# A change to a kernel

A Trainium2 kernel in Tile. Each change is traced through the code before it is run; then its result is given, and at the end why.

## The reference

~~~python
import numpy as np
import jax
import jax.numpy as jnp
def _softmax(x, axis=-1):
    return jax.nn.softmax(x, axis=axis)
def _gelu(x):
    return jax.nn.gelu(x, approximate=True)
def _silu(x):
    return jax.nn.silu(x)
def _sigmoid(x):
    return jax.nn.sigmoid(x)
def _layernorm(x, axis=-1, eps=1e-05):
    m = jnp.mean(x, axis=axis, keepdims=True)
    v = jnp.var(x, axis=axis, keepdims=True)
    return (x - m) / jnp.sqrt(v + eps)
def _scatter_add(tgt, idx, src, axis=0):
    return tgt.at[idx].add(src)
def _segment_sum(src, seg, n):
    return jax.ops.segment_sum(src, seg, n)
kernel_name = 'mk_macaron_d1_jaxref_r8_032874'
def setup_inputs(seed: int=0):
    np.random.seed(seed)
    _w = jnp.asarray
    def _L0_attn_setup():
        import jax, jax.numpy as jnp
        import numpy as np
        BATCH, SEQ, D_MODEL, N_HEADS, D_HEAD = (2, 256, 256, 16, 128)
        ATTN_SCALE = np.sqrt(D_HEAD).astype(np.float32)
        IGNORE = jnp.float32(-100000.0)
        key = jax.random.key(seed)
        ks = jax.random.split(key, 5)
        init = 1.0 / np.sqrt(D_MODEL)
        return {'x': jax.random.normal(ks[0], (BATCH, SEQ, D_MODEL), jnp.float32), 'W_Q': jax.random.normal(ks[1], (N_HEADS, D_MODEL, D_HEAD), jnp.float32) * init, 'W_K': jax.random.normal(ks[2], (N_HEADS, D_MODEL, D_HEAD), jnp.float32) * init, 'W_V': jax.random.normal(ks[3], (N_HEADS, D_MODEL, D_HEAD), jnp.float32) * init, 'W_O': jax.random.normal(ks[4], (N_HEADS, D_HEAD, D_MODEL), jnp.float32) * init, 'b_Q': jnp.zeros((N_HEADS, D_HEAD), jnp.float32), 'b_K': jnp.zeros((N_HEADS, D_HEAD), jnp.float32), 'b_V': jnp.zeros((N_HEADS, D_HEAD), jnp.float32), 'b_O': jnp.zeros((D_MODEL,), jnp.float32)}
    _L0_attn_in = _L0_attn_setup()
    def _L0_ffn_setup():
        import jax, jax.numpy as jnp
        import numpy as np
        H = 256
        E = 8
        TOP_K = 2
        I_MOE = 176
        I_SH = 704
        BS, NT = (2, 64)
        key = jax.random.key(seed)
        ks = jax.random.split(key, 7)
        s = lambda d: (1.0 / np.sqrt(d)).astype(np.float32)
        return {'hidden_states': jax.random.normal(ks[0], (BS, NT, H), jnp.float32), 'gate_w': jax.random.normal(ks[1], (E, H), jnp.float32) * s(H), 'w1': jax.random.normal(ks[2], (E, 2 * I_MOE, H), jnp.float32) * s(H), 'w2': jax.random.normal(ks[3], (E, H, I_MOE), jnp.float32) * s(I_MOE), 'shared_gate_up_w': jax.random.normal(ks[4], (2 * I_SH, H), jnp.float32) * s(H), 'shared_down_w': jax.random.normal(ks[5], (H, I_SH), jnp.float32) * s(I_SH), 'shared_gate_w': jax.random.normal(ks[6], (1, H), jnp.float32) * s(H)}
    _L0_ffn_in = _L0_ffn_setup()
    _d = {'L0_attn_x': _L0_attn_in['x'], 'L0_attn_W_Q': _L0_attn_in['W_Q'], 'L0_attn_W_K': _L0_attn_in['W_K'], 'L0_attn_W_V': _L0_attn_in['W_V'], 'L0_attn_W_O': _L0_attn_in['W_O'], 'L0_attn_b_Q': _L0_attn_in['b_Q'], 'L0_attn_b_K': _L0_attn_in['b_K'], 'L0_attn_b_V': _L0_attn_in['b_V'], 'L0_attn_b_O': _L0_attn_in['b_O'], 'L0_ffn_gate_w': _L0_ffn_in['gate_w'], 'L0_ffn_w1': _L0_ffn_in['w1'], 'L0_ffn_w2': _L0_ffn_in['w2'], 'L0_ffn_shared_gate_up_w': _L0_ffn_in['shared_gate_up_w'], 'L0_ffn_shared_down_w': _L0_ffn_in['shared_down_w'], 'L0_ffn_shared_gate_w': _L0_ffn_in['shared_gate_w']}
    _x0 = _d['L0_attn_x']
    _d['L0_attn_x'] = jax.random.normal(jax.random.fold_in(jax.random.key(seed), 1), (4, 256, 256), dtype=_x0.dtype)
    del _x0
    return _d
def reference(L0_attn_x, L0_attn_W_Q, L0_attn_W_K, L0_attn_W_V, L0_attn_W_O, L0_attn_b_Q, L0_attn_b_K, L0_attn_b_V, L0_attn_b_O, L0_ffn_gate_w, L0_ffn_w1, L0_ffn_w2, L0_ffn_shared_gate_up_w, L0_ffn_shared_down_w, L0_ffn_shared_gate_w):
    def _L0_attn_ref(x, W_Q, W_K, W_V, W_O, b_Q, b_K, b_V, b_O):
        import jax, jax.numpy as jnp
        import numpy as np
        BATCH, SEQ, D_MODEL, N_HEADS, D_HEAD = (2, 256, 256, 16, 128)
        ATTN_SCALE = np.sqrt(D_HEAD).astype(np.float32)
        IGNORE = jnp.float32(-100000.0)
        q = jnp.einsum('bpd,hde->bphe', x, W_Q) + b_Q
        k = jnp.einsum('bpd,hde->bphe', x, W_K) + b_K
        v = jnp.einsum('bpd,hde->bphe', x, W_V) + b_V
        scores = jnp.einsum('bqhe,bkhe->bhqk', q, k) / ATTN_SCALE
        S = x.shape[1]
        causal = jnp.tril(jnp.ones((S, S), bool))
        scores = jnp.where(causal, scores, IGNORE)
        attn = jax.nn.softmax(scores, axis=-1)
        z = jnp.einsum('bkhe,bhqk->bqhe', v, attn)
        out = jnp.einsum('bqhe,hed->bqd', z, W_O) + b_O
        return out
    def _L0_ffn_ref(hidden_states, gate_w, w1, w2, shared_gate_up_w, shared_down_w, shared_gate_w):
        import jax, jax.numpy as jnp
        import numpy as np
        H = 256
        E = 8
        TOP_K = 2
        I_MOE = 176
        I_SH = 704
        BS, NT = (2, 64)
        bs, nt, h = hidden_states.shape
        x = hidden_states.reshape(-1, h)
        T = x.shape[0]
        gu = x @ shared_gate_up_w.T
        g, u = jnp.split(gu, 2, axis=-1)
        shared = jax.nn.silu(g) * u @ shared_down_w.T
        shared = jax.nn.sigmoid(x @ shared_gate_w.T) * shared
        logits = x @ gate_w.T
        probs = jax.nn.softmax(logits.astype(jnp.float32), axis=-1)
        top_w, top_i = jax.lax.top_k(probs, TOP_K)
        top_w = top_w / jnp.sum(top_w, axis=-1, keepdims=True)
        combine = jnp.zeros((T, E), top_w.dtype).at[jnp.arange(T)[:, None], top_i].set(top_w)
        gu_e = jnp.einsum('th,eih->tei', x, w1)
        ge, ue = jnp.split(gu_e, 2, axis=-1)
        he = jax.nn.silu(ge) * ue
        ye = jnp.einsum('tei,ehi->teh', he, w2)
        out = jnp.einsum('teh,te->th', ye, combine.astype(x.dtype)) + shared
        return out.reshape(bs, nt, h)
    x = L0_attn_x
    x = x + 0.5 * _L0_ffn_ref(_layernorm(x, axis=-1), L0_ffn_gate_w, L0_ffn_w1, L0_ffn_w2, L0_ffn_shared_gate_up_w, L0_ffn_shared_down_w, L0_ffn_shared_gate_w)
    x = x + _L0_attn_ref(_layernorm(x, axis=-1), L0_attn_W_Q, L0_attn_W_K, L0_attn_W_V, L0_attn_W_O, L0_attn_b_Q, L0_attn_b_K, L0_attn_b_V, L0_attn_b_O)
    x = x + 0.5 * _L0_ffn_ref(_layernorm(x, axis=-1), L0_ffn_gate_w, L0_ffn_w1, L0_ffn_w2, L0_ffn_shared_gate_up_w, L0_ffn_shared_down_w, L0_ffn_shared_gate_w)
    return x
_drawn_inputs = setup_inputs
def setup_inputs(seed=0):
    import zlib
    import numpy as np
    out = dict(_drawn_inputs(seed))
    spreads = {'L0_attn_b_Q': (0.0, 0.1),
     'L0_attn_b_K': (0.0, 0.1),
     'L0_attn_b_V': (0.0, 0.1),
     'L0_attn_b_O': (0.0, 0.1)}
    factors = {}
    for name, (base, spread) in spreads.items():
        noise = np.random.default_rng([zlib.crc32(name.encode()), seed]).standard_normal(out[name].shape)
        drawn = base * np.exp(spread * noise) if base else spread * noise
        out[name] = jnp.asarray(drawn.astype(out[name].dtype))
    for name, factor in factors.items():
        out[name] = (out[name] * factor).astype(out[name].dtype)
    return out
~~~

## The kernel

This version passes the check below. Parts that the changes do not touch are left out, as marked.

~~~python
import math
from contextlib import ExitStack
import concourse.bass as bass
import concourse.tile as tile
from concourse import mybir
from concourse.masks import make_identity
from concourse._compat import with_exitstack
F32 = mybir.dt.float32
F32R = mybir.dt.float32r
BF16 = mybir.dt.bfloat16
I32 = mybir.dt.int32
AF = mybir.ActivationFunctionType
ALU = mybir.AluOpType
AX = mybir.AxisListType
P = 128
B, S, D = 4, 256, 256
H, DH = 16, 128
E, IM, ISH = 8, 176, 704
NT = B * S // P
TPB = 4
NB = NT // TPB
TB = TPB * P
DC = D // P
GU = 2 * IM
REST = IM - P
HALF = 64
NSC = ISH // P
GH = 2
NG = H // GH
SLOT_TILES = 2 * NT + E - 1
NEG = -1.0e30
LN_EPS = 1e-5
SCALE = 1.0 / math.sqrt(DH)
CONSTS = {
    "ident": P, "before": P, "iota": P, "mask": 3 * P, "rank": NT * E, "thr": E * NT,
    "edge": SLOT_TILES + 1, "tok": 2 * NT,
}
@with_exitstack
def tile_macaron(
    ctx: ExitStack,
    tc: tile.TileContext,
    x,
    w_route,
    w_gu,
# ... lines 45 to 57 stand in the diff
):
    nc = tc.nc
    const = ctx.enter_context(tc.tile_pool(name="const", bufs=1))
    work = ctx.enter_context(tc.tile_pool(name="work", bufs=2))
    small = ctx.enter_context(tc.tile_pool(name="small", bufs=1))
    psum = ctx.enter_context(tc.tile_pool(name="psum", bufs=2, space=bass.MemoryType.PSUM))
    dram = ctx.enter_context(tc.tile_pool(name="dram", bufs=1, space=bass.MemoryType.DRAM))
    def ps_a(name):
        return psum.tile([P, 512], F32, tag="a", name=name, bufs=4)
# ... lines 67 to 70 left out
    normed = dram.tile([B * S, D], F32, name="normed")
    results = dram.tile([SLOT_TILES * P, D], F32, name="results")
    def keep(name, shape, dtype=F32):
        return const.tile(list(shape), dtype, tag=name, name=name)
# ... lines 75 to 88 left out
    def area(name, phase, size, dtype):
        return work.tile([P, size], dtype, tag=name, name=f"{name}_{phase}", bufs=1)
    def area_a(phase):
        t = area("area_a", phase, E * DC * GU, F32R)
        if phase != 2:
            m["w1lo"] = t.rearrange("p (e i) -> p e i", e=E)
            m["w1lo_flat"] = t
            return
        m["wqk0"] = [[carve(t, (q * 2 + i) * W, [DC, GH * DH]) for i in range(2)] for q in range(2)]
        m["wo"] = [carve(t, (4 + i) * W, [GH, D]) for i in range(2)]
        m["wv"] = [carve(t, (6 + i) * W, [DC, GH * DH]) for i in range(2)]
        m["z"] = [[carve(t, 8 * W + i * TB, [TB]) for i in range(2)]]
    def area_b(phase):
        t1 = area("area_b1", phase, 6 * TB, F32R)
# ... lines 103 to 110 left out
    def area_c(phase):
        t1 = area("area_c1", phase, 2688, F32 if phase == 2 else F32R)
        t2 = area("area_c2", phase, 1536, F32)
        if phase == 2:
            m["q"] = [carve(t1, b * TB, [TB]) for b in range(2)]
            m["k"] = [carve(t1, (2 + b) * TB, [TB]) for b in range(2)]
            m["aT"].append(carve(t1, 4 * TB, [3 * P]))
            m["s"] = [carve(t2, b * 3 * P, [3, P]) for b in range(4)]
            return
        m["xgT"] = [[carve(t1, (b * 2 + i) * D, [DC, P]) for i in range(2)] for b in range(3)]
        m["hT"] = [carve(t1, 1536 + b * 384, [2, P]) for b in range(3)]
        m["hL"] = [carve(t1, 1536 + b * 384 + 256, [P]) for b in range(3)]
        m["xg"] = [carve(t2, b * D, [D]) for b in range(4)]
        m["y"] = [carve(t2, 1024 + b * D, [D]) for b in range(2)]
        J = SLOT_TILES
        m["past"] = carve(t2, 0, [2 * NT, J + 1])
# ... lines 127 to 139 stand in the diff
        at += size
    ident = part["ident"]
    mask = part["mask"].rearrange("p (b k) -> p b k", k=P)
    rank = part["rank"].rearrange("p (t e) -> p t e", e=E)
    thr = part["thr"].rearrange("p (e j) -> p e j", e=E)
    tok = part["tok"].rearrange("p (i t) -> p i t", i=2)
    def split(raw, hi, lo, lo_eng=None):
        nc.scalar.copy(hi, raw)
        (lo_eng or nc.vector).tensor_tensor(lo, raw, hi, ALU.subtract)
    def staged(name, shape, src, queue):
        t = work.tile(shape, F32, tag="stage", name=name, bufs=3)
        queue.dma_start(t, src)
        return t
    half = keep("half", [P, TPB])
    nc.gpsimd.memset(half, -0.5)
# ... lines 155 to 185 stand in the diff
    nc.gpsimd.memset(ones, 1.0)
    hid = [keep(f"hid{i}", [P, 2 * P]) for i in range(2)]
    for t in hid:
# ... lines 189 to 237 stand in the diff
            nc.sync.dma_start(
                normed[blk * TB : (blk + 1) * TB, :].rearrange("(t p) d -> p t d", p=P), t
            )
    def turn(blk, n):
        pts = [ps_b(f"lnp_{n}_{blk}_{dc}") for dc in range(DC)]
        for dc in range(DC):
            for tt in range(TPB):
                nc.tensor.transpose(
                    pts[dc][:, tt * P : (tt + 1) * P], xn[n, blk][:, tt, dc * P : (dc + 1) * P], ident
                )
            nc.scalar.copy(xT[blk][0][:, dc, :], pts[dc])
            nc.vector.tensor_tensor(xT[blk][1][:, dc, :], pts[dc], xT[blk][0][:, dc, :], ALU.subtract)
    lg = {}
    lT = {}
    def stat(n, name, shape=(P, NT), dt=F32):
        return small.tile(list(shape), dt, tag=name, name=f"{name}_{n}")
    def logits(blk, n):
        pl = ps_b(f"pl_{n}_{blk}")
        for dc in range(DC):
            passes(pl, [w[:, dc, :] for w in wr], [t[:, dc, :] for t in xT[blk]], dc == 0, dc == DC - 1)
        lT[blk] = work.tile([P, TB], F32, tag="h", name=f"lT_{n}_{blk}")
        nc.vector.tensor_copy(lT[blk][: E + 1, :], pl[: E + 1, :])
    def logits_turn(blk, n):
        if blk == 0:
            lg[n] = stat(n, "lg", (P, NT, E + 1))
        pt = ps_b(f"plt_{n}_{blk}")
        for tt in range(TPB):
            nc.tensor.transpose(
                pt[:, tt * 16 : tt * 16 + E + 1], lT[blk][: E + 1, tt * P : (tt + 1) * P],
                ident[: E + 1, : E + 1],
            )
        nc.vector.tensor_copy(
            lg[n][:, blk * TPB : (blk + 1) * TPB, :],
            pt[:, : TPB * 16].rearrange("p (t e) -> p t e", e=16)[:, :, : E + 1],
        )
    def route(n):
        lo = lg[n][:, :, :E]
        oh = stat(n, "oh", (P, 2, NT, E))
        gates = stat(n, "gates", (P, 3, NT))
        def spread(t):
            return t.unsqueeze(2).to_broadcast([P, NT, E])
        def first_max(src, k, oh_k):
            m = stat(n, f"m{k}")
            nc.vector.tensor_reduce(m, src, AX.X, ALU.max)
            eq = stat(n, "eq", (P, NT, E))
            nc.vector.tensor_tensor(eq, src, spread(m), ALU.is_equal)
            nc.vector.tensor_mul(eq, eq, rank)
            r = stat(n, "r")
            nc.vector.tensor_reduce(r, eq, AX.X, ALU.max)
            nc.vector.tensor_tensor(oh_k, eq, spread(r), ALU.is_equal)
            return m
        m1 = first_max(lo, 1, oh[:, 0])
        rest = stat(n, "rest", (P, NT, E))
        nc.vector.scalar_tensor_tensor(rest, oh[:, 0], -3.0e38, lo, ALU.mult, ALU.add)
        m2 = first_max(rest, 2, oh[:, 1])
# ... lines 293 to 298 stand in the diff
            pr[:, : (NT + 1) * E], before, both.rearrange("p t e -> p (t e)"), start=True, stop=False
        )
        for t in range(NT):
            nc.tensor.matmul(
                pr[:, (t + 1) * E : (NT + 1) * E].rearrange("p (t e) -> p t e", e=E),
                ones,
                both[:, t : t + 1, :].to_broadcast([P, NT - t, E]),
                start=False,
                stop=t == NT - 1,
# ... lines 308 to 310 left out
        more = stat(n, "more", (P, E, NT))
        nc.vector.tensor_tensor(
            more, rk[:, NT, :].unsqueeze(2).to_broadcast([P, E, NT]), thr, ALU.is_gt
# ... lines 314 to 328 left out
        slot = stat(n, "slot", (P, 2 * NT))
        nc.vector.tensor_reduce(slot, atk.rearrange("p k t e -> p (k t) e"), AX.X, ALU.add)
        J = SLOT_TILES
        past = m["past"]
        nc.vector.tensor_tensor(
            past,
            slot.unsqueeze(2).to_broadcast([P, 2 * NT, J + 1]),
            part["edge"].unsqueeze(1).to_broadcast([P, 2 * NT, J + 1]),
            ALU.is_ge,
        )
        tiles = stat(n, "tiles", (P, 2 * NT))
        nc.vector.tensor_reduce(tiles, past, AX.X, ALU.add)
        place = stat(n, "place", (P, 2 * NT))
        nc.vector.scalar_tensor_tensor(place, tiles, -float(P), slot, ALU.mult, ALU.add)
        nc.vector.tensor_scalar(place, place, float(P), None, ALU.add)
        yield gates, None, None
        nc.vector.tensor_tensor(past[:, :, :J], past[:, :, :J], past[:, :, 1:], ALU.subtract)
        here = m["here"]
        for i in range(2):
            for k in range(2):
                ts = slice(k * NT, (k + 1) * NT)
                nc.vector.tensor_tensor(
# ... lines 351 to 363 stand in the diff
        yield gates, None, None
        pi = ps_b(f"pi_{n}")
# ... lines 366 to 372 stand in the diff
            nc.vector.tensor_reduce(
                token, pi[:, : 2 * J].rearrange("p (i j) -> p j i", i=2), AX.X, ALU.add
            )
        done = stat(n, "done", (1, J, E))
        nc.vector.tensor_scalar(end[0:1], end[0:1], float(P), None, ALU.mult)
        nc.vector.tensor_tensor(
            done, end[0:1].unsqueeze(1).to_broadcast([1, J, E]),
            part["edge"][0:1, :J].unsqueeze(2).to_broadcast([1, J, E]), ALU.is_le,
        )
        ex = stat(n, "ex", (1, J))
        nc.vector.tensor_reduce(ex, done, AX.X, ALU.add)
        expert = stat(n, "expert", (1, J), I32)
# ... lines 385 to 395 stand in the diff
            out=m["xg"][j % 4],
            out_offset=None,
            in_=normed[:, :],
            in_offset=bass.IndirectOffsetOnAxis(ap=token[:, j : j + 1], axis=0),
            bounds_check=B * S - 1,
            oob_is_err=True,
        )
    def expert_a(n, j):
        pt = ps_b(f"pxg_{n}_{j}")
        for dc in range(DC):
            nc.tensor.transpose(
                pt[:, dc * P : (dc + 1) * P], m["xg"][j % 4][:, dc * P : (dc + 1) * P], ident
            )
        pt3 = pt[:, :D].rearrange("p (c t) -> p c t", c=DC)
        t = m["xgT"][j % 3]
        nc.scalar.copy(t[0], pt3)
        nc.vector.tensor_tensor(t[1], pt3, t[0], ALU.subtract)
# ... lines 413 to 418 left out
        for dc in range(DC):
# ... lines 420 to 433 left out
    def expert_c(n, j):
# ... lines 435 to 440 left out
        nc.scalar.copy(t.rearrange("p c t -> p (c t)"), ph[:, : 2 * P])
        nc.vector.tensor_tensor(m["hL"][j % 3], ph[:, :P], t[:, 0, :], ALU.subtract)
        nc.vector.tensor_tensor(t[HALF:, 1, :], ph[HALF:, P : 2 * P], t[HALF:, 1, :], ALU.subtract)
    def expert_d(n, j):
        e = chosen[j]
        py = ps_a(f"py_{n}_{j}")
        at = [bass.ds(e * (2 * D) + c * D, D) for c in range(2)]
        t = m["hT"][j % 3]
        passes(py[:, :D], (t[:, 0, :], m["hL"][j % 3]), [w[:, at[0]] for w in w2f], True, False)
        for i in range(2):
            nc.tensor.matmul(py[:, :D], t[:, 1, :], w2f[i][:, at[1]], start=False, stop=i == 1)
# ... lines 452 to 472 stand in the diff
            nc.vector.scalar_tensor_tensor(
                xx, back[t, k], gates[:, k, t : t + 1], xx, ALU.mult, ALU.add
            )
    def shared_up(blk, n):
        xs = xT[blk]
        for i, c in enumerate((NSC, *range(NSC))):
            nm = f"{n}_{blk}_{c}"
            last = c == NSC
            ps = []
            for k in range(1 if last else 2):
                p = ps_a(f"psh_{nm}_{k}")
                for dc in range(DC):
                    passes(
                        p, [w[:, 2 * c + k, dc, :] for w in wsgu], [t[:, dc, :] for t in xs],
                        dc == 0, dc == DC - 1,
                    )
                ps.append(p)
                if k == 0 and not last:
                    yield
            h = work.tile([P, TB], F32, tag="h", name=f"h_{nm}")
            hi = m["hid"][0 if last else 2 * c + 1]
            if last:
                up = slice(HALF, P)
                nc.scalar.activation(h[up], ps[0][:HALF], AF.Silu)
                nc.vector.tensor_mul(h[up], h[up], ps[0][up])
                nc.vector.tensor_copy(hi[up], h[up])
                nc.scalar.copy(hi[:HALF], hi[up])
                nc.vector.tensor_tensor(hi[up], h[up], hi[up], ALU.subtract)
            else:
                nc.scalar.activation(h, ps[0], AF.Silu)
                nc.vector.tensor_mul(h, h, ps[1])
                split(h, hi, m["hid"][2 * c + 2])
            yield
    def shared_down(blk, n, tt, gates):
        cols = slice(tt * P, (tt + 1) * P)
        po = ps_c(f"pso_{n}_{blk}_{tt}")
        for i in range(2):
            nc.tensor.matmul(
                po[:, :D], m["hid"][0][:, cols], wsdown[i][:, NSC, :], start=i == 0, stop=False
            )
        for c in range(NSC):
            passes(
                po[:, :D], [t[:, cols] for t in m["hid"][2 * c + 1 : 2 * c + 3]],
                [w[:, c, :] for w in wsdown], False, c == NSC - 1,
            )
# ... lines 518 to 542 stand in the diff
    units = [(g, blk, j) for g in range(NG) for blk in range(NB) for j in range(GH)]
    def project(i, name):
        g, blk, j = units[i]
        h = g * GH + j
        w = m[f"wqk{g % 2}"]["qk".index(name)]
        pp = ps_a(f"p{name}_{blk}_{h}")
        for dc in range(DC):
            passes(
                pp, [t[:, dc, j * DH : (j + 1) * DH] for t in w], [t[:, dc, :] for t in xT[blk]],
                dc == 0, dc == DC - 1,
            )
        if name == "q":
            nc.scalar.activation(m["q"][i % 2], pp, AF.Identity, bias=bq[:, h : h + 1])
        else:
            nc.vector.tensor_scalar(m["k"][i % 2], pp, bk[:, h : h + 1], None, ALU.add)
    def values(i, b):
        g, blk, _ = units[i]
# ... lines 560 to 571 left out
    def scores(i, b):
        o = b * S
        nm = f"{i}_{b}"
# ... lines 575 to 610 left out
        g, blk, j = units[i]
# ... lines 612 to 623 left out
    def project_out(i, b):
        g, blk, _ = units[i]
# ... lines 626 to 635 left out
    def attention_step(i, extra=()):
        extra = dict(extra)
# ... lines 638 to 655 left out
                project_out(i - 2, b)
            elif j == 1 and nxt:
                values(nxt, b)
        others(0)
        turn_scores(i, 0)
        turn_scores(i, 1)
        do(3)
        others(1)
# ... lines 664 to 711 stand in the diff
                expert_c(n, j - 1)
            if j + 2 < J:
# ... lines 714 to 830 stand in the diff
    from concourse.bass_utils import run_bass_kernel_spmd
    a = {n.removeprefix("L0_"): np.asarray(v) for n, v in inputs.items()}
    w1 = a["ffn_w1"].transpose(2, 0, 1)
    w1 = w1.reshape(DC, P, E, GU).transpose(1, 2, 0, 3)
    sgu = a["ffn_shared_gate_up_w"]
    g, u = sgu[:ISH], sgu[ISH:]
    n = NSC * P
    chunks = np.stack([g[:n].reshape(NSC, P, D), u[:n].reshape(NSC, P, D)], axis=1)
# ... lines 839 to 858 stand in the diff
    consts = {
        "ident": np.eye(P),
        "before": row[:, None] < row[None, :],
        "iota": np.tile(row, (P, 1)),
        "mask": np.concatenate([NEG * (row[:, None] < row[None, :] - o) for o in (0, P, 0)], axis=1),
        "rank": np.tile(E - np.arange(E), (P, NT)),
        "thr": np.tile(P * np.arange(NT), (P, E)),
        "edge": np.tile(P * np.arange(SLOT_TILES + 1), (P, 1)),
        "tok": np.concatenate([row[:, None].repeat(NT, axis=1), np.tile(P * np.arange(NT), (P, 1))], axis=1),
    }
    arrays["consts"] = np.concatenate([consts[n] for n in CONSTS], axis=1).astype(np.float32)
    arrays = {f"in_{n}": np.ascontiguousarray(v) for n, v in arrays.items()}
# ... lines 871 to 880 left out
~~~

## The check

Each version is built for the chip and then run in the instruction-level simulator with its race detector on. The run must end, and the outputs must be finite and agree with the reference within bounds. A version can fail by a data race, a semaphore race, a deadlock, NaN or inf, wrong values, a read of memory that it has not written, or a refusal by the build. The simulator fills memory that was never written with NaN and refuses most reads of bytes that still belong to an earlier tile. Tile gives a tile its slot at its first write; tiles of one tag take their slots in the order in which the code first writes them, while other ready work may be reordered; a deadlock over slots is found when the kernel is built. The race detector takes semaphore waits and drains, with what follows from them, as order. Queue order serves between TensorE's matmuls and transposes, except in the row-tile case below; on another engine it does not order a compute instruction's write after an earlier compute instruction's read, whatever the distance. It also counts as data races, when nothing orders them, two engines on one PSUM bank and 32-partition quadrant, reads included; two matmuls from different row tiles of one tiling mode into one bank and quadrant; and two Pool instructions in which different Q7 cores both read or both write the same 16 partitions, the cores being counted from each operand's start partition. A wait on an engine's compute instruction covers its earlier compute instructions. Most reads of SBUF or PSUM bytes last written under another tensor's name are refused, padding included.

## Change 1, to the kernel above

~~~diff
--- before.py
+++ after.py
@@ -45,13 +45,8 @@
     w_down,
     w_sgu,
     w_sdown,
-    w_q,
-    w_k,
-    w_v,
-    w_o,
-    b_q,
-    b_k,
-    b_v,
+    w_heads,
+    b_qkv,
     b_o,
     consts,
     out,
@@ -127,13 +122,10 @@
         m["here"] = carve(t2, 2 * NT * (J + 1), [2, 2 * NT, J], BF16)
         m["at"] = carve(t2, 1024, [2, NT, E])
     xt = [keep(f"x{blk}", [P, TPB, D]) for blk in range(NB)]
-    def load_x(blk):
-        for tt in range(TPB):
-            t = blk * TPB + tt
-            nc.sync.dma_start(xt[blk][:, tt, :], x[t * P : (t + 1) * P, :])
-    load_x(0)
+    def load_x(blk, t0, t1):
+        rows = slice((blk * TPB + t0) * P, (blk * TPB + t1) * P)
+        nc.sync.dma_start(xt[blk][:, t0:t1, :], x[rows, :].rearrange("(t p) d -> p t d", p=P))
     cst = keep("cst", [P, sum(CONSTS.values())])
-    nc.sync.dma_start(cst, consts)
     part, at = {}, 0
     for name, size in CONSTS.items():
         part[name] = cst[:, at : at + size]
@@ -155,31 +147,19 @@
     wr = [keep(f"wr{i}", [P, DC, P], F32R) for i in range(2)]
     for i in range(2):
         nc.gpsimd.memset(wr[i].bitcast(F32), 0.0)
-    raw = staged("wr_raw", [P, DC, E + 1], w_route, nc.scalar)
-    split(raw, wr[0][:, :, : E + 1], wr[1][:, :, : E + 1])
+    def router_weights():
+        raw = staged("wr_raw", [P, DC, E + 1], w_route, nc.sync)
+        split(raw, wr[0][:, :, : E + 1], wr[1][:, :, : E + 1])
     wsgu = [keep(f"wsgu{i}", [P, 11, DC, P], F32R) for i in range(2)]
     def sgu_weights(c):
         n = slice(c, min(c + 2, 11))
-        raw = staged(f"sgu{c}", [P, n.stop - n.start, DC, P], w_sgu[:, n], nc.scalar)
+        raw = staged(f"sgu{c}", [P, n.stop - n.start, DC, P], w_sgu[:, n], nc.sync)
         split(raw, wsgu[0][:, n], wsgu[1][:, n])
     wsdown = [keep(f"wsdown{i}", [P, NSC + 1, D], F32R) for i in range(2)]
-    nc.gpsimd.memset(wsdown[1][HALF:, NSC, :].bitcast(F32), 0.0)
     def sdown_weights(c):
-        if c < NSC:
-            n = slice(c, min(c + 2, NSC))
-            raw = staged(
-                f"sdown{c}", [P, n.stop - c, D],
-                w_sdown[n.start * P : n.stop * P, :].rearrange("(c p) d -> p c d", p=P), nc.sync,
-            )
-            split(raw, wsdown[0][:, n], wsdown[1][:, n])
-            return
-        raw = work.tile([P, D], F32, tag="stage", name="sdown_half", bufs=3)
-        for i in range(2):
-            nc.sync.dma_start(raw[i * HALF : (i + 1) * HALF, :], w_sdown[NSC * P :, :])
-        nc.scalar.copy(wsdown[0][:, NSC, :], raw)
-        nc.vector.tensor_tensor(
-            wsdown[1][:HALF, NSC, :], raw[:HALF], wsdown[0][:HALF, NSC, :], ALU.subtract
-        )
+        n = slice(c, c + 2)
+        raw = staged(f"sdown{c}", [P, 2, D], w_sdown[:, n], nc.sync)
+        split(raw, wsdown[0][:, n], wsdown[1][:, n])
     one8 = keep("one8", [P, E])
     nc.gpsimd.memset(one8, 1.0)
     ones = keep("ones", [P, P], BF16)
@@ -189,49 +169,41 @@
         nc.gpsimd.memset(t[:, P:], 0.0)
     w1hi = keep("w1hi", [P, E, DC * GU], F32R)
     w2 = [keep(f"w2{i}", [P, E, 2, D], F32R) for i in range(2)]
-    for i in range(2):
-        nc.gpsimd.memset(w2[i][:, :, 1, :].bitcast(F32), 0.0)
     before = keep("before", [P, P], BF16)
     def gu_weights(n, e, lo_eng):
         raw = staged(f"w1_{n}_{e}", [P, DC * GU], w_gu[:, e, :], nc.sync)
         if n == 1:
             nc.scalar.copy(w1hi[:, e], raw)
         lo_eng.tensor_tensor(m["w1lo"][:, e], raw, w1hi[:, e], ALU.subtract)
-    def down_weights(e):
-        es = slice(e, e + 1)
-        raw = work.tile([P, 1, 2, D], F32, tag="stage", name=f"w2_{e}", bufs=3)
-        nc.sync.dma_start(raw[:, :, 0, :], w_down[es, :P, :].rearrange("e p d -> p e d"))
-        for i in range(2):
-            nc.sync.dma_start(
-                raw[i * HALF : i * HALF + REST, :, 1, :],
-                w_down[es, P:, :].rearrange("e p d -> p e d"),
-            )
-        split(raw[:, :, 0, :], w2[0][:, es, 0, :], w2[1][:, es, 0, :])
-        for i in range(2):
-            rows = slice(i * HALF, i * HALF + REST)
-            nc.scalar.copy(w2[0][rows, es, 1, :], raw[rows, :, 1, :])
-        nc.vector.tensor_tensor(
-            w2[1][:REST, es, 1, :], raw[:REST, :, 1, :], w2[0][:REST, es, 1, :], ALU.subtract
-        )
+    def down_weights(e, lo_eng):
+        raw = staged(f"w2_{e}", [P, 2, D], w_down[e], nc.sync)
+        split(raw, w2[0][:, e], w2[1][:, e], lo_eng)
     def passes(ps, ws, xs, start, stop):
         for i, (a, b) in enumerate(((0, 0), (0, 1), (1, 0))):
             nc.tensor.matmul(ps, ws[a], xs[b], start=start and i == 0, stop=stop and i == 2)
     xT = [[keep(f"xT{blk}{i}", [P, DC, TB], F32R) for i in range(2)] for blk in range(NB)]
     xn = {}
+    mvs, rss = {}, {}
+    def stats(blk, n, tt):
+        nm = f"{n}_{blk}"
+        if tt == 0:
+            mvs[blk] = small.tile([P, TPB, 2], F32, tag="mv", name=f"mv_{nm}", bufs=2)
+        st = small.tile([P, 6], F32, tag="st", name=f"st_{nm}_{tt}", bufs=4)
+        nc.vector.bn_stats(st, xt[blk][:, tt, :])
+        return lambda: nc.vector.bn_aggr(mvs[blk][:, tt, :], st)
+    def root(blk, n):
+        rss[blk] = rs = small.tile([P, TPB], F32, tag="rs", name=f"rs_{n}_{blk}", bufs=2)
+        nc.vector.tensor_scalar(rs, mvs[blk][:, :, 1], LN_EPS, None, ALU.add)
+        nc.gpsimd.tensor_tensor(rs, rs, half, ALU.pow)
+    def measure(blk, n):
+        for f in [stats(blk, n, tt) for tt in range(TPB)]:
+            f()
+        root(blk, n)
     def norm(blk, n):
-        nm = f"{n}_{blk}"
-        mv = small.tile([P, TPB, 2], F32, tag="mv", name=f"mv_{nm}", bufs=2)
-        for tt in range(TPB):
-            st = small.tile([P, 6], F32, tag="st", name=f"st_{nm}_{tt}", bufs=2)
-            nc.vector.bn_stats(st, xt[blk][:, tt, :])
-            nc.vector.bn_aggr(mv[:, tt, :], st)
-        rs = small.tile([P, TPB], F32, tag="rs", name=f"rs_{nm}", bufs=2)
-        nc.vector.tensor_scalar(rs, mv[:, :, 1], LN_EPS, None, ALU.add)
-        nc.gpsimd.tensor_tensor(rs, rs, half, ALU.pow)
-        xn[n, blk] = t = work.tile([P, TPB, D], F32, tag="xn", name=f"xn_{nm}", bufs=1)
+        xn[n, blk] = t = work.tile([P, TPB, D], F32, tag="xn", name=f"xn_{n}_{blk}", bufs=1)
         for tt in range(TPB):
             nc.vector.tensor_scalar(
-                t[:, tt, :], xt[blk][:, tt, :], mv[:, tt, 0:1], rs[:, tt : tt + 1],
+                t[:, tt, :], xt[blk][:, tt, :], mvs[blk][:, tt, 0:1], rss[blk][:, tt : tt + 1],
                 ALU.subtract, ALU.mult,
             )
         if n != 2:
@@ -293,6 +265,11 @@
         both = stat(n, "both", (P, NT + 1, E), BF16)
         nc.vector.memset(both[:, NT, :], 0.0)
         nc.vector.tensor_tensor(both[:, :NT, :], oh[:, 0], oh[:, 1], ALU.add)
+        nc.vector.tensor_sub(gates[:, 0, :], m1, m2)
+        nc.vector.tensor_sub(gates[:, 1, :], m2, m1)
+        nc.vector.tensor_copy(gates[:, 2, :], lg[n][:, :, E])
+        nc.scalar.activation(gates, gates, AF.Tanh, scale=0.5)
+        nc.vector.tensor_scalar(gates, gates, 0.25, 0.25, ALU.mult, ALU.add)
         yield gates, None, None
         pr = ps_b(f"pr_{n}")
         nc.tensor.matmul(
@@ -351,13 +328,12 @@
                     here[:, i, ts, :], past[:, ts, :J],
                     tok[:, i, :].unsqueeze(2).to_broadcast([P, NT, J]), ALU.mult,
                 )
-        lanes = []
+        lanes = work.tile([P, 2 * NT, P], BF16, tag="xn", name=f"lanes_{n}", bufs=1)
         for k in range(2):
-            lane = work.tile([P, NT, P], BF16, tag="h", name=f"lane_{n}_{k}")
-            lanes.append(lane)
+            ts = slice(k * NT, (k + 1) * NT)
             nc.vector.tensor_tensor(
-                lane,
-                place[:, k * NT : (k + 1) * NT].unsqueeze(2).to_broadcast([P, NT, P]),
+                lanes[:, ts, :],
+                place[:, ts].unsqueeze(2).to_broadcast([P, NT, P]),
                 part["iota"].unsqueeze(1).to_broadcast([P, NT, P]),
                 ALU.is_equal,
             )
@@ -366,7 +342,7 @@
         for t in range(2 * NT):
             nc.tensor.matmul(
                 pi[:, : 2 * J].rearrange("p (i j) -> p i j", i=2),
-                lanes[t // NT][:, t % NT, :], here[:, :, t, :], start=t == 0, stop=t == 2 * NT - 1,
+                lanes[:, t, :], here[:, :, t, :], start=t == 0, stop=t == 2 * NT - 1,
             )
         token = stat(n, "token", (P, J), I32)
         with nc.allow_low_precision("whole numbers below 1024"):
@@ -385,11 +361,6 @@
         nc.vector.tensor_scalar(expert, ex, float(E - 1), None, ALU.min)
         slot_i = stat(n, "slot_i", (P, 2 * NT), I32)
         nc.vector.tensor_copy(slot_i, slot)
-        nc.vector.tensor_sub(gates[:, 0, :], m1, m2)
-        nc.vector.tensor_sub(gates[:, 1, :], m2, m1)
-        nc.vector.tensor_copy(gates[:, 2, :], lg[n][:, :, E])
-        nc.scalar.activation(gates, gates, AF.Tanh, scale=0.5)
-        nc.vector.tensor_scalar(gates, gates, 0.25, 0.25, ALU.mult, ALU.add)
         yield gates, (expert, token), slot_i
     def fetch(j, token):
         nc.gpsimd.indirect_dma_start(
@@ -452,21 +423,23 @@
         nc.scalar.copy(m["y"][j % 2], py[:, :D])
         nc.sync.dma_start(results[j * P : (j + 1) * P, :], m["y"][j % 2])
     back = {}
-    def fetch_back(blk, n, slot):
-        for tt in range(TPB):
-            t = blk * TPB + tt
-            for k in range(2):
-                back[t, k] = g = work.tile([P, D], F32, tag="back", name=f"back_{n}_{t}_{k}", bufs=4)
-                nc.gpsimd.indirect_dma_start(
-                    out=g,
-                    out_offset=None,
-                    in_=results[:, :],
-                    in_offset=bass.IndirectOffsetOnAxis(
-                        ap=slot[:, k * NT + t : k * NT + t + 1], axis=0
-                    ),
-                    bounds_check=SLOT_TILES * P - 1,
-                    oob_is_err=True,
-                )
+    def fetch_back(t, n, slot):
+        for k in range(2):
+            if t < 2:
+                g = m["xg"][2 * t + k]
+            else:
+                g = work.tile([P, D], F32, tag="back", name=f"back_{n}_{t}_{k}", bufs=4)
+            back[t, k] = g
+            nc.gpsimd.indirect_dma_start(
+                out=g,
+                out_offset=None,
+                in_=results[:, :],
+                in_offset=bass.IndirectOffsetOnAxis(
+                    ap=slot[:, k * NT + t : k * NT + t + 1], axis=0
+                ),
+                bounds_check=SLOT_TILES * P - 1,
+                oob_is_err=True,
+            )
     def combine(t, gates):
         xx = xt[t // TPB][:, t % TPB, :]
         for k in range(2):
@@ -518,25 +491,15 @@
         xx = xt[blk][:, tt, :]
         t = blk * TPB + tt
         nc.vector.scalar_tensor_tensor(xx, po[:, :D], gates[:, 2, t : t + 1], xx, ALU.mult, ALU.add)
-    bq, bk, bv = (keep(f"b{n}", [P, H]) for n in "qkv")
+    bqkv = keep("bqkv", [P, 3, H])
+    bq, bk, bv = (bqkv[:, i, :] for i in range(3))
     bo = keep("bo", [P, D])
     def biases():
-        for t, src in ((bq, b_q), (bk, b_k), (bv, b_v)):
-            nc.sync.dma_start(t, src)
+        nc.sync.dma_start(bqkv, b_qkv)
         nc.sync.dma_start(bo, b_o.partition_broadcast(P))
     raws = {}
     def load_head(g, name):
-        hs = slice(g * GH, (g + 1) * GH)
-        src = {"q": w_q, "k": w_k, "v": w_v, "o": w_o}[name]
-        raws[name] = raw = work.tile([P, DC, GH * DH], F32, tag="stage", name=f"w{name}_raw{g}", bufs=3)
-        if name == "o":
-            nc.sync.dma_start(raw, src[hs].rearrange("h p d -> p h d"))
-        else:
-            for dc in range(DC):
-                nc.sync.dma_start(
-                    raw[:, dc].rearrange("p (h e) -> p h e", h=GH),
-                    src[hs, dc * P : (dc + 1) * P, :].rearrange("h p e -> p h e"),
-                )
+        raws[name] = staged(f"w{name}_raw{g}", [P, 2, GH * DH], w_heads[g, "qkvo".index(name)], nc.sync)
     def split_head(g, name):
         w = {"q": m[f"wqk{g % 2}"][0], "k": m[f"wqk{g % 2}"][1], "v": m["wv"], "o": m["wo"]}[name]
         split(raws[name], w[0], w[1], nc.gpsimd)
@@ -664,48 +627,53 @@
         do(4)
         weigh(i)
         do(5)
-    def weave(main, extra):
-        for i, _ in enumerate(main):
-            for f in extra.get(i, ()):
-                f()
     def add_bo(blk):
         nc.vector.tensor_add(xt[blk], xt[blk], bo.unsqueeze(1).to_broadcast([P, TPB, D]))
-    def ffn_head(n, prefix, extra):
+    def up_then_down(blk, n, state):
+        yield from shared_up(blk, n)
+        for tt in range(TPB):
+            shared_down(blk, n, tt, state["gates"])
+            yield
+    def weave(main, steps, plan):
+        for i in range(steps):
+            if next(main, main) is main:
+                break
+            for f in plan.get(i, ()):
+                f()
+    def ffn(n, ahead, plan, tail_plan):
         state = {}
         def routing():
-            state["gates"], tiles, slot = next(state["steps"])
+            if "steps" not in state:
+                state["steps"] = route(n)
+            state["gates"], tiles, state["slot"] = next(state["steps"])
             if tiles:
                 state["expert"], state["token"] = tiles
-                state["slot"] = slot
-        def begin():
-            state["steps"] = route(n)
-            routing()
-        def main():
-            yield from shared_up(0, n)
-            for tt in range(TPB):
-                shared_down(0, n, tt, state["gates"])
-                yield
-        plan = {
-            0: [lambda: norm(1, n), lambda: logits(0, n)],
-            1: [lambda: turn(1, n)],
-            2: [lambda: logits_turn(0, n), lambda: logits(1, n)],
-            3: [lambda: logits_turn(1, n)],
-            4: [begin],
-            6: [routing],
-            7: [routing],
-            9: [routing, lambda: [fetch(j, state["token"]) for j in range(2)]],
-            13: [lambda: expert_a(n, 0)],
-            14: [lambda: expert_a(n, 1)],
+        def first_fetches():
+            for j in range(4):
+                fetch(j, state["token"])
+        act = {
+            "measure": lambda blk: measure(blk, n),
+            "norm": lambda blk: norm(blk, n),
+            "turn": lambda blk: turn(blk, n),
+            "logits": lambda blk: logits(blk, n),
+            "lturn": lambda blk: logits_turn(blk, n),
+            "route": lambda _: routing(),
+            "fetch": lambda _: first_fetches(),
+            "a": lambda j: expert_a(n, j),
         }
-        for k, fs in extra.items():
-            plan.setdefault(k, []).extend(fs)
-        weave(main(), plan)
-        return state
-    def experts(n, state):
+        def planned(plan):
+            return {
+                k: [f if callable(f) else (lambda f=f: act[f[0]](f[1])) for f in fs]
+                for k, fs in plan.items()
+            }
+        count = 11 + TPB
+        weave(up_then_down(0, n, state), count, planned(plan))
+        rest = up_then_down(1, n, state)
+        weave(rest, ahead, {k - count: v for k, v in planned(plan).items()})
         J = SLOT_TILES
         for j in range(J + 2):
-            if j + 2 < J:
-                fetch(j + 2, state["token"])
+            if j + 4 < J:
+                fetch(j + 4, state["token"])
             if j < J:
                 expert_b(n, j, state["expert"])
             if 1 <= j <= J:
@@ -714,117 +682,143 @@
                 expert_a(n, j + 2)
             if j >= 2:
                 expert_d(n, j - 2)
-    def ffn_tail(n, state, extra):
-        def main():
-            yield from shared_up(1, n)
-            for tt in range(TPB):
-                shared_down(1, n, tt, state["gates"])
-                yield
-        fetch_back(0, n, state["slot"])
-        weave(main(), extra)
+        weave(rest, count, tail_plan(state))
+    def also(plan, more):
+        for k, fs in more:
+            plan.setdefault(k, []).extend(fs)
+        return plan
+    def heads(g, *names):
+        return [lambda n=n: load_head(g, n) for n in names]
+    def splits(g, *names):
+        return [lambda n=n: split_head(g, n) for n in names]
     for area_x in (area_a, area_b, area_c):
         area_x(1)
+    load_x(0, 0, 2)
+    load_x(0, 2, 4)
+    measure(0, 1)
+    nc.sync.dma_start(cst[:, :P], consts[:, :P])
     sgu_weights(10)
+    router_weights()
     norm(0, 1)
-    load_x(1)
+    sgu_weights(0)
+    load_x(1, 0, 4)
+    nc.sync.dma_start(cst[:, P:], consts[:, P:])
     turn(0, 1)
-    for c in range(0, 10, 2):
-        sgu_weights(c)
-    nc.vector.tensor_copy(before, part["before"])
-    heads = lambda g, *names: [lambda n=n: load_head(g, n) for n in names]
-    splits = lambda g, *names: [lambda n=n: split_head(g, n) for n in names]
-    state = ffn_head(
-        1,
-        None,
-        {
-            1: [lambda: sdown_weights(NSC)],
-            3: [lambda: sdown_weights(0)],
-            4: [lambda: sdown_weights(2)],
-            5: [lambda: sdown_weights(4)],
-            **{6 + e: [lambda e=e: gu_weights(1, e, nc.vector if e % 2 else nc.gpsimd), lambda e=e: down_weights(e)] for e in range(E)},
-            14: [lambda: expert_a(1, 1), biases],
-        },
-    )
-    experts(1, state)
-    area_a(2)
-    gates = state["gates"]
-    com = lambda t: (lambda: combine(t, gates))
-    ffn_tail(
-        1,
-        state,
-        {
+    def tail1(state):
+        gates, slot = state["gates"], state["slot"]
+        def come(t):
+            combine(t, gates)
+            stats(t // TPB, 2, t % TPB)()
+        state1.update(state, come=come)
+        area_a(2)
+        for t in range(TPB):
+            fetch_back(t, 1, slot)
+        return {
             0: heads(0, "q", "k", "v"),
-            3: splits(0, "q"),
-            4: splits(0, "k"),
-            5: splits(0, "v") + heads(0, "o"),
-            6: [com(0)],
-            8: [com(1)],
-            9: splits(0, "o"),
-            10: [com(2)],
-            11: [com(3), lambda: fetch_back(1, 1, state["slot"]), lambda: norm(0, 2)],
-            13: [lambda: turn(0, 2)],
-        },
-    )
+            1: splits(0, "q"),
+            2: splits(0, "k"),
+            3: [lambda: come(0), *splits(0, "v"), *heads(0, "o")],
+            5: [lambda: come(1)],
+            6: splits(0, "o"),
+            7: [lambda: come(2)],
+            8: [lambda: come(3), lambda: root(0, 2)],
+            9: [lambda: [fetch_back(TPB + t, 1, slot) for t in range(TPB)], lambda: norm(0, 2)],
+            10: [lambda: turn(0, 2)],
+        }
+    state1 = {}
+    plan = {
+        0: [("measure", 1)],
+        1: [lambda: sgu_weights(2), ("norm", 1)],
+        2: [("turn", 1), ("logits", 0)],
+        3: [lambda: sgu_weights(4), ("lturn", 0)],
+        4: [("logits", 1)],
+        5: [lambda: sgu_weights(6), ("lturn", 1)],
+        6: [("route", 0), lambda: nc.vector.tensor_copy(before, part["before"])],
+        7: [lambda: sgu_weights(8)],
+        8: [("route", 0), lambda: sdown_weights(4)],
+        9: [("route", 0), lambda: sdown_weights(0)],
+        10: [lambda: sdown_weights(2)],
+        12: [("route", 0), ("fetch", 0), biases],
+        16: [("a", 0)],
+        17: [("a", 1)],
+    }
+    also(plan, [(3 + e, [lambda e=e: gu_weights(1, e, nc.gpsimd)]) for e in range(E)])
+    also(plan, [(8 + e, [lambda e=e: down_weights(e, nc.vector)]) for e in range(E)])
+    ffn(1, 3, plan, tail1)
     area_b(2)
     area_c(2)
     project(0, "q")
     project(0, "k")
     values(0, 0)
     for tt in range(TPB):
-        combine(TPB + tt, gates)
+        state1["come"](TPB + tt)
+    root(1, 2)
     values(0, 1)
     last = len(units) - 1
     for i in range(last + 1):
         g, r = divmod(i, 4)
         extra = {}
         if i == 0:
-            extra[1] = [lambda: norm(1, 2)]
-            extra[4] = [lambda: turn(1, 2), lambda: add_bo(0)]
+            extra = {1: [lambda: norm(1, 2)], 3: [lambda: turn(1, 2)], 5: [lambda: add_bo(0)]}
         if i == 1:
-            extra[4] = [lambda: add_bo(1)]
+            extra = {5: [lambda: add_bo(1)]}
         if g + 1 < NG:
-            if r == 0:
-                extra.setdefault(2, []).extend(heads(g + 1, "q", "k"))
-                extra.setdefault(5, []).extend(splits(g + 1, "q"))
-            if r == 1:
-                extra.setdefault(2, []).extend(splits(g + 1, "k"))
-                extra.setdefault(5, []).extend(heads(g + 1, "v"))
-            if r == 2:
-                extra.setdefault(2, []).extend(splits(g + 1, "v"))
-        if g > 0:
-            if r == 0:
-                extra.setdefault(4, []).extend(heads(g, "o"))
-            if r == 1:
-                extra.setdefault(1, []).extend(splits(g, "o"))
+            also(extra, {
+                0: [(2, heads(g + 1, "q", "k")), (5, splits(g + 1, "q"))],
+                1: [(2, splits(g + 1, "k")), (5, heads(g + 1, "v"))],
+                2: [(2, splits(g + 1, "v"))],
+                3: [],
+            }[r])
+        if g > 0 and r == 0:
+            also(extra, [(4, heads(g, "o"))])
+        if g > 0 and r == 1:
+            also(extra, [(1, splits(g, "o"))])
         if i == last:
-            extra[0] = [lambda: norm(0, 3)]
-            extra[4] = [lambda: turn(0, 3)]
+            extra = {
+                2: [lambda: measure(0, 3)], 4: [lambda: norm(0, 3)], 5: [lambda: turn(0, 3)]
+            }
         attention_step(i, extra)
     for b in range(2):
         project_out(last - 1, b)
     for area_x in (area_a, area_b, area_c):
         area_x(3)
-    state = ffn_head(
-        3, None, {e: [lambda e=e: gu_weights(3, e, nc.gpsimd)] for e in range(E)}
-    )
-    experts(3, state)
-    gates = state["gates"]
-    def finish(t):
-        combine(t, gates)
+    def tail3(state):
+        gates, slot = state["gates"], state["slot"]
+        def finish(t):
+            combine(t, gates)
+            if t < TPB:
+                write(t)
+        for t in range(NT):
+            fetch_back(t, 3, slot)
+        return {
+            3: [lambda: finish(0)],
+            5: [lambda: finish(1)],
+            7: [lambda: finish(2)],
+            8: [lambda: finish(3)],
+            9: [lambda: finish(4)],
+            10: [lambda: write(4), lambda: finish(5)],
+            11: [lambda: write(5), lambda: finish(6)],
+            12: [lambda: write(6), lambda: finish(7)],
+            13: [lambda: write(7)],
+        }
+    def write(t):
         nc.sync.dma_start(out[t * P : (t + 1) * P, :], xt[t // TPB][:, t % TPB, :])
-    fin = lambda t: (lambda: finish(t))
-    ffn_tail(
-        3,
-        state,
-        {
-            6: [fin(0)],
-            8: [fin(1)],
-            10: [fin(2)],
-            11: [fin(3), lambda: fetch_back(1, 3, state["slot"])],
-        },
-    )
-    for tt in range(TPB):
-        finish(TPB + tt)
+    plan = {
+        0: [("measure", 1)],
+        1: [("logits", 0)],
+        2: [("norm", 1)],
+        3: [("lturn", 0)],
+        4: [("turn", 1)],
+        5: [("logits", 1)],
+        6: [("lturn", 1)],
+        7: [("route", 0)],
+        9: [("route", 0)],
+        10: [("route", 0)],
+        13: [("route", 0), ("fetch", 0)],
+        15: [("a", 0), ("a", 1)],
+    }
+    also(plan, [(e, [lambda e=e: gu_weights(3, e, nc.gpsimd)]) for e in range(E)])
+    ffn(3, 1, plan, tail3)
 def kernel(**inputs):
     import numpy as np
     import concourse.bacc as bacc
@@ -839,20 +833,26 @@
     sgu = np.concatenate([chunks.reshape(2 * n, D), g[n:], u[n:]], axis=0)
     sgu = sgu.reshape(2 * NSC + 1, P, DC, P).transpose(3, 0, 2, 1)
     route = np.concatenate([a["ffn_gate_w"], a["ffn_shared_gate_w"]], axis=0)
+    w2 = a["ffn_w2"].transpose(0, 2, 1)
+    rest = np.pad(w2[:, P:], ((0, 0), (0, HALF - REST), (0, 0)))
+    down = np.stack([w2[:, :P], np.concatenate([rest, rest], axis=1)], axis=2)
+    sdown = a["ffn_shared_down_w"].T
+    sdown = np.concatenate([sdown, sdown[n:]], axis=0).reshape(NSC + 1, P, D).transpose(1, 0, 2)
+    heads = [
+        a[f"attn_W_{n}"].reshape(NG, GH, DC, P, DH).transpose(0, 3, 2, 1, 4).reshape(NG, P, DC, GH * DH)
+        for n in "QKV"
+    ]
+    heads.append(a["attn_W_O"].reshape(NG, GH, DH, D).transpose(0, 2, 1, 3))
+    heads = np.stack(heads, axis=1)
     arrays = {
         "x": a["attn_x"].reshape(B * S, D),
         "w_route": route.T.reshape(DC, P, E + 1).transpose(1, 0, 2),
         "w_gu": w1.reshape(P, E, DC * GU),
-        "w_down": a["ffn_w2"].transpose(0, 2, 1),
+        "w_down": down,
         "w_sgu": sgu,
-        "w_sdown": a["ffn_shared_down_w"].T,
-        "w_q": a["attn_W_Q"],
-        "w_k": a["attn_W_K"],
-        "w_v": a["attn_W_V"],
-        "w_o": a["attn_W_O"],
-        "b_q": a["attn_b_Q"].T,
-        "b_k": a["attn_b_K"].T,
-        "b_v": a["attn_b_V"].T,
+        "w_sdown": sdown,
+        "w_heads": heads,
+        "b_qkv": np.stack([a[f"attn_b_{n}"].T for n in "QKV"], axis=1),
         "b_o": a["attn_b_O"],
     }
     row = np.arange(P)
~~~

### Trace

1. Hunks in order.
- Parameters: w_q/k/v/o become `w_heads`, three biases become `b_qkv`.
- `load_x(blk, t0, t1)` does one DMA per range; the `cst` load moves and is cut at column P.
- Router, sgu and sdown loads go on nc.sync. The zero memsets of `wsdown[1][HALF:]` and `w2[i][:, :, 1]` go; `down_weights` is one DMA and one split.
- `norm` splits into `stats`/`root`/`norm` (mv 2, rs 2, st 4 slots).
- Gates move before the first yield of `route`. Lanes move from tag "h" to tag "xn".
- `fetch_back` takes one t and uses `xg` for t<2.
- Biases and heads use packed arrays.
- `weave`, `ffn`, the plans, the tails and the host packing are rewritten.

2. Host shapes.
- w_down: `w2[:, :P]` is [8,128,256]. The rest is 48 rows padded to 64 and doubled to 128; stacking on axis 2 gives [8,128,2,256], and `w_down[e]` is [P,2,D].
- sdown: 704 + 64 = 768 = 6·128, giving [P,6,D]; c=0,2,4 cover 0..5.
- heads: Q/K/V give [8,128,2,256] as (g, p, dc, h·e). O goes [8,2,128,256] → [8,128,2,256]. The stack gives [8,4,128,2,256].
- b_qkv is [128,3,16].
- The dict order matches the parameter order.

All raws match their split targets.

3. Do the lost zeros matter? The half chunk has hid[0] rows 0..63 = high part and 64..127 = low part. `wsdown[1]` was [lo;0], giving hi·lo. Now [lo;lo] adds lo·lo, which belongs to the exact product. The same holds for `w2[1]`, against `t[HALF:, 1, :]` holding the low part. Rows 48..63 and 112..127 of both w2 tiles are written by split from padded zeros, so no byte goes unwritten.

4. Yield counts. `shared_up` yields once for c=5 and twice for each of five chunks, 11 in all. `shared_down` adds 4, giving 15 = count. The first `weave` takes all 15, so shared_down tt=3 of block 0 is traced before block 1 overwrites `m["hid"]`.
- n=1, ahead=3: steps 0 (last chunk), 1 (c=0,k=0), 2 (k=1); no `ps_a` tile is left held into the experts. Keys 15, 16, 17 run there: down_weights(7), a 0, a 1.
- n=3, ahead=1: only key 15 is needed, and it runs.
- Tail of n=1: 12 yields remain and the largest key is 10.
- Tail of n=3: 14 remain, i=0..13, so key 13 with write(7) runs before the break.

5. Weights before use, n=1. Chunk 10 and chunks 0,1 are loaded before. c=1 starts at step 3, with sgu 2 traced in plan 1. c=2 at 5 has plan 3; c=3 at 7 has plan 5; c=4 at 9 has plan 7. shared_down starts at step 11, with sdown at 8, 9, 10. w1 e=0..7 come at 3..10, w2 at 8..15, before the first `expert_b`. `before` is copied at 6 and first read by the second route call at 8.

6. Route calls. The printed yields number four; calls are at 6,8,9,12 and at 7,9,10,13. `("fetch", 0)` follows the fourth, in which `token` is written. Gates come with the first call, before step 11. They need m1, m2 and column E of `lg`; `("lturn", 1)` is at 5 (n=1) and 6 (n=3). `state["slot"]` is `slot_i` when `tail_plan(state)` is called.

7. Lanes in tag "xn", one slot. Bytes: 16·128·2 = 4096, against 4·256·4 = 4096 for xn, so no growth. Order for n=1: xn_1_0, xn_1_1 (plan 1, turned at 2), lanes (9, last read at 12), xn_2_0 in the tail. For n=3: xn_3_0 in unit 31, xn_3_1 at 2 and turned at 4, lanes at 10. Every reader of a predecessor precedes the successor's first write, so no slot cycle forms.

8. Tag "h" has two slots. For n=3, lT_0 is made at 1, step 2 takes one h, and lturn 0 comes at 3. lT_1 is made at 5, step 6 takes one h, and lturn 1 comes in plan 6. Two live tiles at most.

9. Can four prefetched gathers hit live bytes? `xg` covers area_c2 floats 0..1023. `past` takes 16·24 = 384 floats, `here` 736 bf16 = 368 floats, ending at 752. Both overlap xg. The last read of `here` is the `pi` matmuls, traced before the fetch. These are carves of one tile, so Tile orders the write after the reads. In the loop fetch(j+4) writes xg[j%4]; expert_a(j) ran at trip j-2, or before the loop for j=0,1. Middle trip j=10: fetch(14) into xg[2], last read by expert_a(10) at trip 8. Last: j=18 fetches 22. All closed.

10. `fetch_back` into xg. t=0,1 fill xg[0..3] after expert_a(22) read xg[2]. `y` starts at float 1024 and is disjoint. n=1: t=2,3 take the four "back" slots. t=4..7 are traced at step 9, after come(2) at 7 and come(3) at 8, so t=4,5 get slots. t=6 waits for combine(4), traced later. Is there a cycle? combine(4) needs back[4], gates and xt[1], none of which needs the gather of t=6. The Pool work printed between is nothing; root(0,2) and the split of "o" were earlier and root(1,2) comes after. n=3: t=4 waits for combine(2) at 7, which needs only back[2]. No cycle.

11. Statistics. `measure` holds four st tiles of four slots. mv order: 1_0, 1_1, 2_0, 2_1, 3_0, 3_1; each reuse follows the norm of the tile two before. come(0..3) fill all four columns of mv_2_0 before root(0,2); come(4..7) likewise before root(1,2). xt[0] at step 3 already has its shared part. norm(1,2) and add_bo(1) keep their order.

12. Is xt[0] final at measure(0,3) in unit 31? project_out(i-2) there stands beside `elif j == 1 and nxt`, and the after-loop call is for unit 30. That implies calls at j=0, so block 0 of the last group is added in unit 30. The `if` line is left out; the old code took norm(0,3) even earlier, in that same unit, at key 0.

13. Final writes. In tail 3 shared_down of block 1 runs at i=10..13. write(4) is in plan 10, write(5) in 11, write(6) in 12, write(7) in 13, each after its tt and its combine. Adding combine(4) at 9 before the shared term is only another order of sums.

14. Staging has three slots. Tail 1: q,k,v at 0, splits at 1,2,3, then o. Attention: q,k at 2, o at 4, split q at 5; three live. DMAs from sync do no cast. `split(..., nc.gpsimd)` touches SBUF only.

15. Weighing. No fault was followed to an end. Riskiest new access: the gathers into `m["xg"]` both early and in the tail, closed by the carves of one tile and by `expert_a(n, j)` running two trips before `fetch(j + 4)`. Remaining doubt lies in the left-out attention lines and slot scheduling. The forecast is a pass.

Verdict before the run: it passes the check (chance of passing: 84 in 100).

### Result

The version passed the check.

## Why change 1 passed

A near version gave wrong values:

~~~text
output 0 (4, 256, 256): relative error 8.599e-02 (under 2e-2 is asked for); farthest at (3, 99, 230): 2.901765823364258 for 3.9569334983825684
~~~

From that version to this one:

~~~diff
--- before.py
+++ after.py
@@ -797,6 +797,8 @@
             8: [lambda: finish(3)],
             9: [lambda: finish(4)],
-            10: [lambda: write(4), lambda: finish(5), lambda: write(5)],
-            11: [lambda: finish(6), lambda: write(6), lambda: finish(7), lambda: write(7)],
+            10: [lambda: write(4), lambda: finish(5)],
+            11: [lambda: write(5), lambda: finish(6)],
+            12: [lambda: write(6), lambda: finish(7)],
+            13: [lambda: write(7)],
         }
     def write(t):
~~~

The easiest place to break is the end of `tail3`, where each `write(t)` sends out an `xt` tile that the shared expert may not have reached. With `ffn(3, 1, plan, tail3)`, one of the 15 yields of `up_then_down(1, n, state)` is spent before the experts. The last `weave` therefore takes 14. Its steps i=0..9 finish `shared_up`, and `shared_down` for tt=0..3 runs at i=10..13. A plan entry runs after the main step of its number, so tiles 4, 5, 6 and 7 are complete only from keys 10, 11, 12 and 13. The passing lines put `write(4)` to `write(7)` exactly there, each after its `finish`.

The near version had `write(5)` at 10 and `write(6)`, `write(7)` at 11. Those tiles left without their shared term, which was added to `xt` afterwards and never stored. Its message fits: (3, 99, 230) is row 3·256 + 99 = 867, in tile 6 (rows 768 to 895). The values are finite because every byte was written.

The deciding rule is Tile's dependency tracking: it keeps the traced order of a read and a later write, so a store traced too early is correctly synchronised and still wrong. Key 10 for `write(4)` was right in both versions.

The trace in hindsight. The forecast was right. Step 13 decided it, with the yield count of step 4: `shared_down` at i=10..13 and each write after its tt and its combine. The near run confirms that this placement matters.

Step 1 is false in "Router, sgu and sdown loads go on nc.sync": the sdown loads were on `nc.sync` already; only the router and sgu loads moved, from `nc.scalar`.

Step 15 named the gathers into `m["xg"]` as the riskiest access. They are sound, but the near version failed at the writes of step 13.

Step 12 rested on a left-out `if` line, and step 15 left attention and slot scheduling open. The pass settles these for the build and the simulator; a chip run is not run.

To carry over. When final stores are woven into a generator's steps, count the yields left after any part consumed earlier, and check that each tile's store is traced after every term added to it, because Tile faithfully orders a store that was traced too early.
